# A change to a kernel

A Trainium2 kernel in raw Bass. Each change is traced through the code before it is run; then its result is given, and at the end why.

## The inputs

From the reference program:

~~~python
kernel_name = 'mk_seq_postln_d1_jaxref_r4_386a6e'
_drawn_inputs = setup_inputs
def setup_inputs(seed: int=0):
    np.random.seed(seed)
    _w = jnp.asarray
    def _L0_attn_setup():
        import jax, jax.numpy as jnp
        import numpy as np
        B, N, D = (2, 1024, 512)
        H, DH, W = (8, 128, 128)
        SCALE = 8.0
        def _l2norm(t):
            return t / jnp.maximum(jnp.linalg.norm(t, axis=-1, keepdims=True), 1e-12)
        key = jax.random.key(seed)
        ks = jax.random.split(key, 5)
        return {'x': jax.random.normal(ks[0], (B, N, D), jnp.float32), 'Wq': jax.random.normal(ks[1], (H * DH, D), jnp.float32) * 0.02, 'Wkv': jax.random.normal(ks[2], (2 * H * DH, D), jnp.float32) * 0.02, 'q_scale': jnp.ones((DH,), jnp.float32), 'k_scale': jnp.ones((DH,), jnp.float32), 'Wg': jax.random.normal(ks[3], (H, D), jnp.float32) * 0.02, 'bg': jnp.zeros((H,), jnp.float32), 'Wo': jax.random.normal(ks[4], (D, H * DH), jnp.float32) * 0.02}
    _L0_attn_in = _L0_attn_setup()
    def _L0_ffn_setup():
        import jax, jax.numpy as jnp
        import numpy as np
        B, S, DIM = (2, 512, 512)
        INTER = 256
        E = 8
        K = 2
        N_SHARED = 1
        ROUTE_SCALE = 1.0
        key = jax.random.key(seed)
        ks = jax.random.split(key, 8)
        s_in = 1.0 / np.sqrt(DIM)
        s_hid = 1.0 / np.sqrt(INTER)
        return {'x': jax.random.normal(ks[0], (B, S, DIM), dtype=jnp.float32), 'gate_w': jax.random.normal(ks[1], (E, DIM), dtype=jnp.float32) * s_in, 'w1': jax.random.normal(ks[2], (E, INTER, DIM), dtype=jnp.float32) * s_in, 'w2': jax.random.normal(ks[3], (E, DIM, INTER), dtype=jnp.float32) * s_hid, 'w3': jax.random.normal(ks[4], (E, INTER, DIM), dtype=jnp.float32) * s_in, 'ws1': jax.random.normal(ks[5], (N_SHARED * INTER, DIM), dtype=jnp.float32) * s_in, 'ws2': jax.random.normal(ks[6], (DIM, N_SHARED * INTER), dtype=jnp.float32) * s_hid, 'ws3': jax.random.normal(ks[7], (N_SHARED * INTER, DIM), dtype=jnp.float32) * s_in}
    _L0_ffn_in = _L0_ffn_setup()
    _d = {'L0_attn_x': _L0_attn_in['x'], 'L0_attn_Wq': _L0_attn_in['Wq'], 'L0_attn_Wkv': _L0_attn_in['Wkv'], 'L0_attn_q_scale': _L0_attn_in['q_scale'], 'L0_attn_k_scale': _L0_attn_in['k_scale'], 'L0_attn_Wg': _L0_attn_in['Wg'], 'L0_attn_bg': _L0_attn_in['bg'], 'L0_attn_Wo': _L0_attn_in['Wo'], 'L0_ffn_gate_w': _L0_ffn_in['gate_w'], 'L0_ffn_w1': _L0_ffn_in['w1'], 'L0_ffn_w2': _L0_ffn_in['w2'], 'L0_ffn_w3': _L0_ffn_in['w3'], 'L0_ffn_ws1': _L0_ffn_in['ws1'], 'L0_ffn_ws2': _L0_ffn_in['ws2'], 'L0_ffn_ws3': _L0_ffn_in['ws3']}
    _x0 = _d['L0_attn_x']
    _d['L0_attn_x'] = jax.random.normal(jax.random.fold_in(jax.random.key(seed), 1), (4, 1024, 512), dtype=_x0.dtype)
    del _x0
    return _d
def setup_inputs(seed=0):
    import zlib
    import numpy as np
    out = dict(_drawn_inputs(seed))
    spreads = {'L0_attn_q_scale': (1.0, 0.6), 'L0_attn_k_scale': (1.0, 0.6), 'L0_attn_bg': (0.0, 0.8)}
    factors = {'L0_attn_Wq': 2.705, 'L0_attn_Wg': 5.837}
    for name, (base, spread) in spreads.items():
        noise = np.random.default_rng([zlib.crc32(name.encode()), seed]).standard_normal(out[name].shape)
        drawn = base * np.exp(spread * noise) if base else spread * noise
        out[name] = jnp.asarray(drawn.astype(out[name].dtype))
    for name, factor in factors.items():
        out[name] = (out[name] * factor).astype(out[name].dtype)
    return out
~~~

## The kernel

This version passes the check below. Parts that the changes do not touch are left out, as marked.

~~~python
from contextlib import ExitStack
import concourse.bass as bass
from concourse import mybir
ALU = mybir.AluOpType
ACT = mybir.ActivationFunctionType
F32 = mybir.dt.float32
F32R = mybir.dt.float32r
BF16 = mybir.dt.bfloat16
U32 = mybir.dt.uint32
I32 = mybir.dt.int32
AX_X = mybir.AxisListType.X
P = 128
D = 512
DC = D // P
H = 8
T = 4096
NT = T // P
BLOCKS = 8
E = 8
I = 256
# ... lines 21 to 23 left out
GRP = 512
HPG = GRP // P
NX = (2 * T + E * (P - 1)) // P
NX += NX % 2
S1 = 12
G = 2
NG = NT // G
SLOTS = E * T + NX * P
NQ = NX + NT
NCOL = 3 * H * P + H + E
DG = D + E
NSC = 2 * NT
RS = 24
# ... lines 37 to 44 stand in the diff
        def sbuf(stack, name, shape, dt=F32):
            return stack.enter_context(nc.sbuf_tensor(name, shape, dt))
        bank = [ctx.enter_context(nc.psum_tensor(f"bank{i}", [P, GRP], F32)) for i in range(8)]
        psA, psS, psT, psO, psY = bank[0:2], bank[2:4], bank[4:6], bank[6], bank[7]
        ident = sbuf(ctx, "ident", [P, P])
        rstd = sbuf(ctx, "rstd", [P, 1])
        nhalf = sbuf(ctx, "nhalf", [P, HPG])
# ... lines 52 to 95 left out
        kTh = sbuf(sa, "kTh", [P, 2, H, P], F32R)
# ... lines 97 to 102 left out
        pT = sbuf(sa, "pT", [P, HPG, 2 * P])
# ... lines 104 to 110 left out
        xr = sbuf(sa, "xr", [P, 2, DG])
# ... lines 112 to 115 left out
        flag = sbuf(sa, "flag", [P, NT // 2])
        mask = sbuf(sa, "mask", [P, 3, P])
        ssum = sbuf(sa, "ssum", [P, HPG])
        ssmax = sbuf(sa, "ssmax", [P, HPG])
        rnorm = sbuf(sa, "rnorm", [P, HPG])
# ... lines 121 to 126 left out
        gs = sbuf(sa, "gs", [P, H])
        stage = [pp[:, :, :].rearrange("p h (a c) -> p (h a c)", c=GRP // 2).rearrange("p (c n) -> p c n", n=GRP),
                 passing_k[:, :, :]]
        stage += [passing[:, i, :, :] for i in range(4)]
        sa.close()
        sb = ExitStack()
        s3 = ExitStack()
# ... lines 134 to 140 stand in the diff
        rs2 = sbuf(s3, "rs2", [P, 2, 2])
        nm2 = sbuf(s3, "nm2", [P, 2, 2])
        s3.close()
        s1 = ExitStack()
        sbuf(s1, "to_the_low_parts", [P, E, DC, GRP])
        w13_f = [sbuf(s1, f"w13_f{e}", [P, DC, GRP]) for e in range(E)]
        s1.close()
# ... lines 148 to 151 left out
        bx = sbuf(sb, "bx", [P, 4, D])
# ... lines 153 to 157 left out
        eo = sbuf(sb, "eo", [P, 2, D])
        w2e = sbuf(sb, "w2e", [P, E, IC, GRP])
        jx = sbuf(sb, "jx", [P, NX, E])
        jp128 = sbuf(sb, "jp128", [P, NX])
        idx_u = sbuf(sb, "idx_u", [P, NX], U32)
        dst_u = sbuf(sb, "dst_u", [P, NX], U32)
        slot_f = sbuf(sb, "slot_f", [P, 2, NX])
        slot_w = sbuf(sb, "slot_w", [P, NX])
        expert_of = sbuf(sb, "expert_of", [P, NX], I32)
# ... lines 167 to 174 left out
        sbuf(sb, "to_the_shared_low_part", [P, 3 * H * P // 2 - NX * (E + 7) - 14 * E])
        sh13l = sbuf(sb, "sh13l", [P, DC, GRP], F32R)
        sbuf(sb, "to_the_end_of_xr", [P, 2, DG])
        bx2 = sbuf(sb, "bx2", [P, 1, D])
# ... lines 179 to 182 left out
        kv_clear = sem("kv_clear")
# ... lines 184 to 232 left out
        x2_out = [sem(f"x2_out{i}") for i in range(2)]
# ... lines 234 to 257 left out
        tx_s = sem("tx_s")
# ... lines 259 to 261 left out
        sil_s = sem("sil_s")
        g_s = sem("g_s")
        tg_s = sem("tg_s")
        gt_s = sem("gt_s")
        eo_s = sem("eo_s")
        res_s2 = sem("res_s2")
        wres_s = sem("wres_s")
# ... lines 269 to 275 stand in the diff
        fmv = sem("fmv")
        fve = sem("fve")
        frs = sem("frs")
        fnm = sem("fnm")
        o_s = sem("o_s")
        o_out = [sem(f"o_out{i}") for i in range(2)]
        turns = {e.engine: sem(f"turns{n}") for n, e in enumerate((nc.sync, nc.gpsimd, nc.vector, nc.tensor))}
# ... lines 283 to 302 left out
        def stages(s, middle):
            return (middle or s < NT), (middle or 1 <= s <= NT), (middle or s >= 2)
        def kind(q):
            return None if q < 0 or q >= NQ else "ex" if S1 <= q < S1 + NX else "sh"
        def row(q, q0):
            return q - S1 if kind(q0) == "ex" else q if q0 < S1 else q - NX
        def interior(q):
            return S1 + 4 <= q < S1 + NX - 4
        def taken(q, q0):
            return (res_s2 if kind(q0) == "sh" else wres_s), row(q, q0) + 1
        def stored(q, q0):
            return (eo_out if kind(q0) == "sh" else exo_out)[q0 % 2], 8 * (row(q, q0) - q0 % 2) + 16
        def place(q0):
            return (q0 + 2) % 4 if kind(q0) == "ex" else row(q0, q0) % 5
        def rows_of(q0):
            b = place(q0)
            return bx[:, b, :] if b < 4 else bx2[:, b - 4, :]
        def landed(q, q0):
            if kind(q0) == "ex":
                return bxg_in[place(q0)], 4 * (row(q, q0) - q0 % 4) + 16
            return bx_in[place(q0)], 16 * (row(q, q0) // 5 + 1)
        def place_free(q, q0):
# ... lines 325 to 331 stand in the diff
            with eng.Fori((S1 + 4) // 4, (S1 + NX - 4) // 4) as i:
                for k in range(4):
                    step(4 * i + k, S1 + 4 + k)
            for q in range(S1 + NX - 4, NQ + 1):
                step(q, q)
        PAIRS = NT // 2
        FIRST = S1 + NX
        SLOT_Q = S1 - 3
        EARLY = S1 // 2
        ORDER = [6, 0, 7, 1, 8, 9, 2, 10, 3, 11, 4, 12, 5, 13, 14, 15]
        AT = [3, 4, 5, 6, 7, 8, 10, 11, 12, 13, 14, 15, 16, 17, 18, 20]
        assert sorted(ORDER) == list(range(PAIRS))
        assert all(c < EARLY or at >= 2 * c + 2 - S1 for c, at in zip(ORDER, AT))
        AFTER = range(PAIRS, PAIRS + 2)
        def pair_at(q0):
# ... lines 347 to 355 stand in the diff
            for n in range(NW):
                if n >= 6:
                    sp.wait_ge(w_lo, n - 5)
                if n < 6:
                    c0 = [0, H * P, GRP, H * P + GRP, 2 * H * P, 2 * H * P + GRP][n]
                    src = wqkvT[:, c0:c0 + GRP].rearrange("(c p) n -> p c n", p=P)
                else:
                    src = woT[(n - 6) * HPG * P:(n - 5) * HPG * P, :].rearrange("(c p) n -> p c n", p=P)
                sp.dma_start(stage[n % 6], src).then_inc(w_in[n % 6], 16)
            def weights(e):
                src = w13T[e, :, :].rearrange("(c p) n -> p c n", p=P)
                sp.dma_start(w13_f[e][:, :, :], src).then_inc(w13_in[e], 16)
            def load(q, q0):
                sp.dma_start(rows_of(q0), x2_d[row(q, q0) * P:(row(q, q0) + 1) * P, :]).then_inc(bx_in[place(q0)], 16)
# ... lines 370 to 376 stand in the diff
                if middle or s + 1 < NT:
                    if middle or s >= 1:
                        sp.wait_ge(x_lo, s)
                        settled(sp)
# ... lines 381 to 394 stand in the diff
            in_steps(sp, step)
            sp.wait_ge(proj, 7 * NT)
            sp.wait_ge(x_lo, NT + 1)
            sp.wait_ge(ss_s, 4 * NT)
            for q in range(3):
                load(q, q)
            weights(0)
            weights(1)
            store_rows(NT - 2, 0)
            sp.wait_ge(sim_s, 4 * NT)
            sp.dma_start(sh2[:, :, :], w2T[E, :, :].rearrange("(c p) n -> p c n", p=P)).then_inc(sh2_in, 16)
# ... lines 406 to 408 left out
            store_rows(NT - 1, 1)
            sp.wait_ge(wo_s, 2 * NT)
            load(4, 4)
            def load_pair(n):
                b, c = n % 4, ORDER[n]
                if n >= 4:
                    sp.wait_ge(o_s, 2 * (n - 4) + 2)
                for dst, src in ((ga, eo_d), (gb, eo_d[T:2 * T, :])):
# ... lines 417 to 425 stand in the diff
                    sp.wait_ge(o_s, 2 * n + k + 1)
                    sp.dma_start(out[(2 * c + k) * P:(2 * c + k + 1) * P, :], oo[:, n % 2, k, :]).then_inc(o_out[n % 2], 16)
            def combine(n):
                if 2 <= n:
                    store_pair(n - 2)
                if n + 2 < PAIRS:
                    load_pair(n + 2)
            def step(q, q0):
                par = q0 % 2
                for k in ((5, 6) if q0 == 3 else (q0 + 3,)):
                    if kind(k) == "sh":
                        sp.wait_ge(*place_free(k, k))
                        load(k, k)
# ... lines 439 to 445 stand in the diff
                        sp.wait_ge(eo_out[i], 16 * S1 // 2)
                    sp.wait_ge(h_s, FIRST)
                    load_pair(0)
                    load_pair(1)
                if pair_at(q0) is not None:
                    combine(pair_at(q0))
            tile_steps(sp, step)
            for n in AFTER:
                combine(n)
            for q in o_out:
                sp.wait_ge(q, 16 * NT // 2)
        @block.gpsimd
        def _(pool):
# ... lines 459 to 468 left out
            pool.memset(empty[:, :, 0], float(2 * T)).then_inc(tok0, 1)
# ... lines 470 to 478 left out
            pool.affine_select(out=ident[:, :], in_=ident[:, :], compare_op=ALU.not_equal, fill=1.0, base=0,
                               pattern=[[-1, P]], channel_multiplier=1).then_inc(consts, 1)
            pool.affine_select(out=mask[:, 1, :], in_=mask[:, 1, :], compare_op=ALU.is_ge, fill=-BIG, base=0,
                               pattern=[[-1, P]], channel_multiplier=1).then_inc(consts, 1)
            pool.affine_select(out=mask[:, 0, :], in_=mask[:, 0, :], compare_op=ALU.is_ge, fill=-BIG, base=0,
                               pattern=[[1, P]], channel_multiplier=-1).then_inc(consts, 1)
            for i in range(0, NT // 2, BLOCKS // 2):
                pool.memset(flag[:, i:i + 1], -BIG).then_inc(consts, 1)
            def group_constants():
                pool.iota(rec[:, :, :, 0], pattern=[[P, G], [T, 2]], base=0, channel_multiplier=1,
                          allow_small_or_imprecise_dtypes=True).then_inc(rec_id, 1)
                pool.iota(rec_last[:, :, :, 0], pattern=[[P, G], [T, 2]], base=T - G * P, channel_multiplier=1,
# ... lines 491 to 493 left out
                pool.iota(rev[:, :], pattern=[[-1, E]], base=E, channel_multiplier=0,
                          allow_small_or_imprecise_dtypes=True).then_inc(route_const, 1)
                pool.iota(e_base[:, :], pattern=[[T, E]], base=0, channel_multiplier=0,
                          allow_small_or_imprecise_dtypes=True).then_inc(route_const, 1)
                pool.iota(carry[:, :], pattern=[[T, E]], base=0, channel_multiplier=0,
                          allow_small_or_imprecise_dtypes=True).then_inc(route_const, 1)
                pool.wait_ge(route_const, 6)
                pool.affine_select(out=tri[:, :], in_=tri[:, :], compare_op=ALU.is_ge, fill=0.0, base=-1,
                                   pattern=[[1, P]], channel_multiplier=-1).then_inc(route_const, 1)
            def table_constants():
                pool.wait_ge(wo_s, 2 * NT)
                pool.iota(jx[:, :, :], pattern=[[1, NX], [0, E]], base=0, channel_multiplier=0,
                          allow_small_or_imprecise_dtypes=True).then_inc(b_const, 1)
# ... lines 507 to 513 stand in the diff
            def scatter_records(g, tiles):
                last = isinstance(g, int) and g == NG - 1
                slots, records = (slot_last, rec_last) if last else (slot_u, rec)
                pool.wait_ge(rt, slots_at(g))
                if not last:
                    pool.wait_ge(rec_id, g + 1)
                settled(pool)
                for t in tiles:
                    for k in range(2):
                        pool.indirect_dma_start(out=slot_d,
                                                out_offset=bass.IndirectOffsetOnAxis(slots[:, k, t:t + 1], 0),
                                                in_=records[:, t, k, :], in_offset=None).then_inc(scat, 16)
            def next_ids(g):
                pool.wait_ge(scat, 32 * G * (g + 1))
                settled(pool)
                pool.tensor_scalar(rec[:, :, :, 0], rec[:, :, :, 0], float(G * P), None, ALU.add).then_inc(rec_id, 1)
# ... lines 530 to 534 left out
            def normalise(u, g):
                pool.wait_ge(gs_s, 2 * u + g + 1)
                pool.wait_ge(exp_s, 2 * u + g + 1)
                pool.tensor_tensor(pp[:, g * HPG:(g + 1) * HPG, :], pp[:, g * HPG:(g + 1) * HPG, :],
                                   gs[:, g * HPG:(g + 1) * HPG].unsqueeze(2).to_broadcast([P, HPG, 2 * P]),
# ... lines 540 to 543 left out
            def step(s, j, middle=False, group=None):
# ... lines 545 to 556 left out
                if middle or s + 1 < NT:
# ... lines 558 to 569 left out
            row_power(NT - 2)
            normalise(NT - 1, 0)
            normalise(NT - 1, 1)
            next_ids(NG - 3)
            row_power(NT - 1)
# ... lines 575 to 583 left out
            pool.indirect_dma_start(out=slot_t[0:NX, :], out_offset=None, in_=slot_d.rearrange("(r c) a -> r (c a)", c=P),
                                    in_offset=bass.IndirectOffsetOnAxis(blk_u[0:NX, 0:1], 0)).then_inc(tok_in, 16)
            def gather(q, q0):
# ... lines 587 to 589 left out
                pool.tensor_copy(idxc[:, b, :], idx_u[:, bass.ds(row(q, q0), 1)]).then_inc(idxc_s, 1)
                pool.wait_ge(idxc_s, row(q, q0) + 1)
                settled(pool)
                pool.indirect_dma_start(out=bx[:, b, :], out_offset=None, in_=x2_d,
                                        in_offset=bass.IndirectOffsetOnAxis(idxc[:, b, :], 0)).then_inc(bxg_in[b], 16)
            def scatter_results(q, q0):
                par = q0 % 2
                if q0 >= S1 + 2:
                    pool.wait_ge(*stored(q - 2, q0 - 2))
                    settled(pool)
                pool.tensor_copy(dstc[:, par, :], dst_u[:, bass.ds(row(q, q0), 1)]).then_inc(dstc_s, 1)
                pool.wait_ge(*taken(q, q0))
# ... lines 602 to 609 stand in the diff
                pool.tensor_tensor(ga[:, b, :, :], ga[:, b, :, :], gb[:, b, :, :], ALU.add).then_inc(gab_s, 1)
            def pair_power(n):
                pool.wait_ge(fve, n + 1)
                if n >= 2:
                    pool.wait_ge(o_s, 2 * n - 2)
                pool.tensor_tensor(rs2[:, n % 2, :], ve2[:, :], nhalf[:, 0:2], ALU.pow).then_inc(frs, 1)
            def step(q, q0):
                if kind(q0 + 3) == "ex":
# ... lines 618 to 624 stand in the diff
                if q0 in (5, SLOT_Q, SLOT_Q + 1):
                    weight_low(max(0, q0 - SLOT_Q + 6) if q0 > 5 else 0)
                if q0 == FIRST + 2:
                    add_pair(0)
                if pair_at(q0) is not None:
                    n = pair_at(q0)
                    if n + 1 < PAIRS:
# ... lines 632 to 635 left out
        def _(act):
# ... lines 637 to 641 left out
            def weight_high(n):
                act.wait_ge(w_in[n % 6], 16 * (n // 6 + 1))
                if n < 6:
                    c0 = QKV_COLS[W_LOADS[n]]
                    dst = wh[:, :, c0:c0 + GRP]
                else:
                    act.wait_ge(w_lo, 6)
                    dst = woh[:, (n - 6) * HPG:(n - 5) * HPG, 0:D]
                act.activation(dst, stage[n % 6], ACT.Copy).then_inc(w_hi, 1)
            weight_high(0)
            act.wait_ge(wg_in, 32)
            act.activation(wh[:, :, 3 * H * P:3 * H * P + H], wgs[:, 0, :, :], ACT.Copy)
            act.wait_ge(gate_centred, 1)
            act.activation(wh[:, :, 3 * H * P + H:NCOL], wgs[:, 1, :, :], ACT.Copy).then_inc(wg_split, 1)
            weight_high(1)
            def weight_hi(e):
                act.wait_ge(w13_in[e], 16)
                act.activation(w13h[:, e, :, :], w13_f[e][:, :, :], ACT.Copy).then_inc(f_hi, 1)
            def split_b(q, q0):
                par = q0 % 2
                act.wait_ge(tx_s, q + 1)
                if q0 >= 2:
                    act.wait_ge(h_s, q - 1)
                act.activation(bh[:, par, :, :], bank[par][:, :], ACT.Copy).then_inc(bx_hi, 1)
            def squares(s, j, n, first=False):
                act.wait_ge(proj, projected(s, PROJ_QK[j]))
                if not first:
                    act.wait_ge(ss_s, n)
                act.activation(sq[:, :], psA[j % 2][:, :], ACT.Square).then_inc(sq_s, 1)
            def heads_T(u, g, par, middle):
# ... lines 672 to 677 stand in the diff
                if not middle and u == 0 and g == 0:
                    act.wait_ge(w_lo, NW)
                act.activation(kTh[:, par, g * HPG:(g + 1) * HPG, :], psT[1][:, :], ACT.Copy).then_inc(qk_hi, 1)
            def exps(u, g):
                act.wait_ge(nmx_s, 2 * u + g + 1)
                for h in range(g * HPG, (g + 1) * HPG):
                    ins = act.activation(pp[:, h, :], pp[:, h, :], ACT.Exp, bias=nmx[:, h:h + 1],
                                         accum_out=esum[:, h:h + 1])
                ins.then_inc(exp_s, 1)
            def p_T(u, g, first):
                for b in range(2):
# ... lines 689 to 691 left out
                    act.activation(pT[:, 2 * b:2 * b + 2, :], psT[b][:, :], ACT.Copy).then_inc(ptev, 1)
            def o_high(u, g, first):
# ... lines 694 to 696 left out
                act.activation(oh[:, g * HPG:(g + 1) * HPG, :], psO[:, :], ACT.Copy).then_inc(o_hi, 1)
            def v_copy(s, g, par, wait):
# ... lines 699 to 701 left out
                if g == 0:
                    act.activation(vv[:, par, 0:HPG, :], psA[0][:, :], ACT.Copy).then_inc(v_s, 1)
                    return
                act.activation(vv[:, par, HPG:HPG + 2, :], psA[1][:, 0:GRP // 2], ACT.Copy)
                act.wait_ge(proj, projected(s, "v2"))
                act.activation(vv[:, par, HPG + 2:H, :], psY[:, 0:GRP // 2], ACT.Copy).then_inc(v_s, 1)
# ... lines 708 to 715 left out
            def step(s, j, middle=False, group=None):
# ... lines 717 to 746 left out
                if u_first:
                    act.wait_ge(wog_s, 1)
                    act.activation(woh[:, :, D:DG], psO[:, 0:H * E].rearrange("p (h e) -> p h e", e=E), ACT.Copy)\
# ... lines 750 to 760 left out
            def turned(q, q0):
                par = q0 % 2
                act.wait_ge(tg_s, q + 1)
                if q0 >= 2:
                    act.wait_ge(eo_s, q - 1)
                act.activation(gT[:, par, :, :], bank[4 + par][:, 0:I], ACT.Copy).then_inc(gt_s, 1)
            def silu(q, q0):
# ... lines 768 to 771 left out
                act.activation(gg[:, par, :], bank[2 + par][:, 0:I], ACT.Silu).then_inc(sil_s, 1)
            act.wait_ge(sh_in, 16)
            act.wait_ge(proj, 7 * NT)
            act.wait_ge(x_lo, NT + 1)
            act.activation(sh13h[:, :, :], sh_raw[:, :, :], ACT.Copy).then_inc(f_hi, 1)
            u = NT - 1
# ... lines 778 to 808 left out
            def step(q, q0):
                par = q0 % 2
                if q0 + 1 < NQ:
                    split_b(q + 1, q0 + 1)
                turned(q - 1, q0 - 1)
                if q0 < NQ:
                    silu(q, q0)
                if kind(q0 - 1) == "ex":
                    act.wait_ge(eo_s, q)
# ... lines 818 to 823 stand in the diff
                    act.wait_ge(wo_s, 2 * NT)
                if q0 in (3, 4):
                    for e in (2 * q0 - 2, 2 * q0 - 1):
                        act.dma_start(w13_f[e][:, :, :], w13T[e, :, :].rearrange("(c p) n -> p c n", p=P))\
                           .then_inc(w13_in[e], 16)
                if 5 <= q0 < 9:
                    for e in (2 * q0 - 10, 2 * q0 - 9):
# ... lines 831 to 838 left out
        def _(pe):
            def turn_tokens(q, q0):
# ... lines 841 to 844 left out
                for c in range(DC):
                    mm = pe.transpose(bank[par][:, c * P:(c + 1) * P], rows_of(q0)[:, c * P:(c + 1) * P], ident[:, :])
                mm.then_inc(tx_s, 1)
            def expert_at(j):
                settled(pe)
                return nc.values_load(expert_of[0:1, bass.ds(j, 1)], engines=[mybir.EngineType.PE], min_val=0,
                                      max_val=E - 1, skip_runtime_bounds_check_because="it is a count cut off at E - 1")
            def hidden(q, q0):
# ... lines 853 to 858 left out
                if q0 == S1:
                    pe.wait_ge(f_lo, E + 1)
                    pe.wait_ge(experts_s, 1)
                if kind(q0) == "ex":
                    e = expert_at(row(q, q0))
                    hi, lo = (w[:, bass.ds(e, 1), :, :].rearrange("p a c n -> p (a c) n") for w in (w13h, w13l))
                else:
                    hi, lo = sh13h[:, :, :], sh13l[:, :, :]
                for c in range(DC):
                    for k, (a, b) in enumerate(((bh, hi), (bh, lo), (bl, hi))):
                        mm = pe.matmul(bank[2 + par][:, :], a[:, par, c, :], b[:, c, :], start=(c == 0 and k == 0),
                                       stop=(c == DC - 1 and k == 2))
                mm.then_inc(h_s, 1)
            def turn_g(q, q0):
# ... lines 873 to 876 left out
                for m in range(IC):
                    mm = pe.transpose(bank[4 + par][:, m * P:(m + 1) * P], gg[:, par, m * P:(m + 1) * P], ident[:, :])
                mm.then_inc(tg_s, 1)
            def expert_out(q, q0):
# ... lines 881 to 886 left out
                if q0 == S1:
                    pe.wait_ge(w2_in, 16 * E)
                if kind(q0) == "ex":
                    w2 = w2e[:, bass.ds(expert_at(row(q, q0)), 1), :, :].rearrange("p a c n -> p (a c) n")
                else:
                    w2 = sh2[:, :, :]
                for m in range(IC):
                    mm = pe.matmul(bank[6 + par][:, :], gT[:, par, m, :], w2[:, m, :], start=(m == 0), stop=(m == IC - 1))
                mm.then_inc(eo_s, 1)
# ... lines 896 to 950 left out
            def turn_qk(u, g, first):
                for b in range(2):
# ... lines 953 to 957 left out
                    for h in range(HPG):
# ... lines 959 to 961 left out
            def scores(u, g, first):
                pe.wait_ge(trev, 4 * u + 2 * g + 2)
                if first and g == 0:
                    pe.wait_ge(kv_clear, 2)
                for b in range(2):
                    if not (first and g == 0):
                        pe.wait_ge(masked, 8 * u + 4 * (g - 1) + 2 * b + 2)
                    for hh in range(2):
                        h = g * HPG + 2 * b + hh
                        for k, (a, w) in enumerate(((qTh, kTh), (qTh, kTl), (qTl, kTh))):
# ... lines 972 to 974 left out
            def turn_p(u, g):
                pe.wait_ge(pn_s, 2 * u + g + 1)
                for b in range(2):
# ... lines 978 to 981 left out
                    for hh in range(2):
                        for k in range(2):
                            mm = pe.transpose(psT[b][:, (2 * hh + k) * P:(2 * hh + k + 1) * P],
                                              pp[:, g * HPG + 2 * b + hh, k * P:(k + 1) * P], ident[:, :])
                    mm.then_inc(pt_s, 1)
            def values(u, g, first):
# ... lines 988 to 993 left out
                for hh in range(HPG):
                    for k in range(2):
                        mm = pe.matmul(psO[:, hh * P:(hh + 1) * P], vv[:, k, g * HPG + hh, :],
                                       pT[:, hh, k * P:(k + 1) * P], start=(k == 0), stop=(k == 1))
                mm.then_inc(pv_s, 1)
            def project_out(w, first, last=False, group=None):
# ... lines 1000 to 1007 left out
                if group is not None:
                    count_choices(group, psA[1][:, DG - D // 2:])
                for out, cols in ((psA[1][:, 0:DG - D // 2], slice(D // 2, DG)), (psY[:, 0:D // 2], slice(0, D // 2))):
# ... lines 1011 to 1053 left out
            u = NT - 1
# ... lines 1055 to 1062 left out
            pe.wait_ge(masked, 8 * NT)
# ... lines 1064 to 1072 left out
            pe.wait_ge(ptev, 4 * NT)
            turn_g(0, 0)
            pe.wait_ge(rt, routed(NG - 2, 17))
            pe.wait_ge(res_s, 2 * NT - 1)
# ... lines 1077 to 1079 left out
            pe.wait_ge(o_lo, 2 * NT)
            expert_out(0, 0)
            pe.wait_ge(res_s, 2 * NT)
            expert_out(1, 1)
            def step(q, q0):
                if q0 == SLOT_Q:
                    pe.wait_ge(tok_in, 16)
                    pe.wait_ge(gt_s, q0 - 1)
                    rows = slot_t[0:NX, :].rearrange("j (p a) -> j p a", a=2)
                    for n in range(2):
                        pe.transpose(bank[4 + q0 % 2][:, I + n * NX:I + (n + 1) * NX], rows[:, :, n], ident[0:NX, 0:NX])\
# ... lines 1091 to 1096 left out
                if q0 == 3:
                    pe.wait_ge(gt_s, 2)
                    count_choices(NG - 1, bank[4 + q0 % 2][:, I:GRP])
# ... lines 1100 to 1102 left out
        def _(dve):
            dve.memset(vv[:, 1, :, :], 0.0).then_inc(kv_clear, 1)
            def weight_low(n):
# ... lines 1106 to 1109 left out
                else:
                    hi, lo = (q[:, (n - 6) * HPG:(n - 5) * HPG, 0:D] for q in (woh, wol))
                dve.tensor_tensor(lo, stage[n % 6], hi.bitcast(F32), ALU.subtract).then_inc(w_lo, 1)
            dve.wait_ge(gate_sum, 1)
            dve.scalar_tensor_tensor(out=wgs[:, 1, :, :], in0=psO[:, 0:E].unsqueeze(1).to_broadcast([P, DC, E]),
                                     scalar=-1.0 / D, in1=wgs[:, 1, :, :], op0=ALU.mult, op1=ALU.add)\
# ... lines 1116 to 1129 left out
            def split_b(q, q0):
                par = q0 % 2
                dve.wait_ge(bx_hi, q + 1)
                dve.tensor_tensor(bl[:, par, :, :].rearrange("p c n -> p (c n)"), bank[par][:, :],
                                  bh[:, par, :, :].rearrange("p c n -> p (c n)").bitcast(F32), ALU.subtract)\
                   .then_inc(bx_lo, 1)
            def sums(s, j, first=False):
# ... lines 1137 to 1140 left out
                dve.tensor_reduce(ssum[:, :], sq[:, :].rearrange("p (h d) -> p h d", d=P), AX_X, ALU.add)\
# ... lines 1142 to 1146 left out
            def scale(s, j, attn_on):
# ... lines 1148 to 1151 left out
                dve.tensor_tensor(qkn[:, j, :].rearrange("p (h d) -> p h d", d=P),
                                  psA[j % 2][:, :].rearrange("p (h d) -> p h d", d=P),
                                  rnorm[:, :].unsqueeze(2).to_broadcast([P, HPG, P]), ALU.mult).then_inc(scaled, 1)
            def heads_low(u, g, upar, first):
                heads = slice(g * HPG, (g + 1) * HPG)
# ... lines 1157 to 1165 left out
                dve.tensor_tensor(kTl[:, upar, heads, :].rearrange("p h d -> p (h d)"), psT[1][:, :],
                                  kTh[:, upar, heads, :].rearrange("p h d -> p (h d)").bitcast(F32), ALU.subtract)\
                   .then_inc(trev, 1)
            def mask_max(u, g, upar, first):
                for b in range(2):
# ... lines 1171 to 1175 left out
                    for hh in range(2):
                        h = g * HPG + 2 * b + hh
                        dve.tensor_tensor_reduce(
                            pp[:, h, :], psS[b][:, hh * 2 * P:(hh + 1) * 2 * P],
                            mask[:, 1 - upar:3 - upar, :].rearrange("p k j -> p (k j)"), 1.0, -3e38, ALU.add, ALU.max,
                            mx[:, h:h + 1]).then_inc(masked, 1)
                dve.wait_ge(masked, 8 * u + 4 * g + 4)
                dve.tensor_scalar(nmx[:, g * HPG:(g + 1) * HPG], mx[:, g * HPG:(g + 1) * HPG], -1.0, None, ALU.mult)\
                   .then_inc(nmx_s, 1)
            def gate_scale(u, g, first):
                c = slice(g * HPG, (g + 1) * HPG)
# ... lines 1187 to 1189 left out
                dve.scalar_tensor_tensor(out=gden[:, c], in0=ez[:, c], scalar=1.0, in1=esum[:, c],
                                         op0=ALU.add, op1=ALU.mult).then_inc(gden_s, 1)
# ... lines 1192 to 1195 left out
            def o_low(u, g):
                dve.wait_ge(o_hi, 2 * u + g + 1)
                dve.tensor_tensor(ol[:, g * HPG:(g + 1) * HPG, :].rearrange("p h d -> p (h d)"), psO[:, :],
                                  oh[:, g * HPG:(g + 1) * HPG, :].rearrange("p h d -> p (h d)").bitcast(F32),
                                  ALU.subtract).then_inc(o_lo, 1)
            def add_gate(s, par, first=False, early=False):
# ... lines 1202 to 1204 left out
                dve.tensor_tensor(zb[:, :], psY[:, GRP // 2:GRP // 2 + H], bgb[:, :], ALU.add)
                if not early:
                    dve.wait_ge(lg_read, s - 1)
                dve.tensor_copy(xr[:, par, D:DG], psY[:, GRP // 2 + H:GRP // 2 + H + E]).then_inc(z_read, 1)
            def first_tile():
# ... lines 1210 to 1219 left out
                dve.memset(kTh[:, 1, :, :].bitcast(F32), 0.0)
                dve.memset(kTl[:, 1, :, :].bitcast(F32), 0.0).then_inc(kv_clear, 1)
                dve.wait_ge(consts, 8)
            def layernorm_stats(src, n, bn, m, v, prev):
# ... lines 1224 to 1230 left out
                dve.tensor_scalar(vareps[:, :], mv[:, 1:2], EPS, None, ALU.add).then_inc(v, 1)
            def add_rows(w, par, half):
                if half == 0:
# ... lines 1234 to 1236 left out
                    dve.tensor_tensor(xr[:, par, D // 2:DG], psA[1][:, 0:DG - D // 2], xr[:, par, D // 2:DG], ALU.add)\
                       .then_inc(res_s, 1)
                else:
                    dve.wait_ge(wo_s, 2 * w + 2)
                    dve.tensor_tensor(xr[:, par, 0:D // 2], psY[:, 0:D // 2], xr[:, par, 0:D // 2], ALU.add)\
                       .then_inc(res_s, 1)
            def row_stats(w, par, w_first):
                dve.wait_ge(res_s, 2 * w + 2)
                layernorm_stats(xr[:, par, 0:D], w, bn_s, mv_s, ve_s, None if w_first else rstd_s)
            def finish_rows(w, par, t):
                dve.wait_ge(rstd_s, w + 1)
                dve.tensor_scalar(xr[:, par, :], xr[:, par, :], mv[:, 0:1], rstd[:, 0:1], ALU.subtract, ALU.mult)\
                   .then_inc(x2_s, 1)
                dve.wait_ge(x2_s, w + 1)
                dve.tensor_copy(logits[:, t, :], xr[:, par, D:DG]).then_inc(lg_read, 1)
# ... lines 1252 to 1263 left out
            def route_choose(g, first=False, last=False):
# ... lines 1265 to 1270 left out
                chained(dve.tensor_reduce(r_m[:, :], scores_e[:, :, :], AX_X, ALU.add), g, 1)
                chained(dve.reciprocal(r_m[:, :], r_m[:, :]), g, 2)
                chained(dve.tensor_tensor(scores_e[:, :, :], scores_e[:, :, :], per_tile(r_m[:, :]), ALU.mult), g, 3)
                for k, (src, chosen) in enumerate(((scores_e, first_e), (left, second_e))):
# ... lines 1275 to 1281 left out
                    if k == 0:
                        chained(dve.scalar_tensor_tensor(out=left[:, :, :], in0=chosen[:, :, :], scalar=-2.0,
                                                         in1=scores_e[:, :, :], op0=ALU.mult, op1=ALU.add), g, 9)
                chained(dve.tensor_tensor(both_e[:, :, :], first_e[:, :, :], second_e[:, :, :], ALU.add), g, 15)
            def route_rank(g, count, n):
                dve.wait_ge(counts, n)
                chained(dve.tensor_tensor(rank[:, :, :], count[:, 0:G * E].rearrange("p (t e) -> p t e", e=E),
                                          per_expert(carry[:, :]), ALU.add), g, 16)
                chained(dve.tensor_tensor(carry[:, :], count[:, G * E:G * E + E], carry[:, :], ALU.add), g, 17)
            def route_slots(g, n=20, dst=slot_u):
                for k, chosen in enumerate((first_e, second_e)):
                    chained(dve.tensor_tensor(work[:, :, :], rank[:, :, :], chosen[:, :, :], ALU.mult), g, n + 2 * k)
                    chained(dve.tensor_reduce(slot_w4[:, k, :], work[:, :, :], AX_X, ALU.add), g, n + 1 + 2 * k)
                chained(dve.tensor_copy(dst[:, :, :], slot_w4[:, :, :]), g, n + 4)
            def step(s, j, middle=False, group=None):
# ... lines 1297 to 1311 left out
                if out_on:
                    add_rows(w, par, 0)
                    if j == 1 and group is not None:
                        route_rank(group, psA[1][:, DG - D // 2:], group + 1)
# ... lines 1316 to 1334 left out
                if u_first:
                    dve.wait_ge(wog_hi, 1)
                    dve.tensor_tensor(wol[:, :, D:DG], psO[:, 0:H * E].rearrange("p (h e) -> p h e", e=E),
                                      woh[:, :, D:DG].bitcast(F32), ALU.subtract).then_inc(wog_lo, 1)
# ... lines 1339 to 1348 left out
            def set_mask(s, i, first=False):
                if not first:
                    dve.wait_ge(masked, 8 * (s - 1))
                dve.tensor_scalar(mask[:, 2, :], mask[:, 0, :], flag[:, bass.ds(i, 1)], None, ALU.add)\
                   .then_inc(mask_s, 1)
                dve.wait_ge(mask_s, i + 1)
            in_steps(dve, step)
            def gate_hidden(q, q0):
                par = q0 % 2
                dve.wait_ge(sil_s, q + 1)
                dve.tensor_tensor(gg[:, par, :], bank[2 + par][:, I:2 * I], gg[:, par, :], ALU.mult).then_inc(g_s, 1)
# ... lines 1360 to 1372 stand in the diff
            add_rows(u - 1, 0, 1)
            row_stats(u - 1, 0, False)
            heads_low(u, 1, u % 2, False)
            mask_max(u, 0, u % 2, False)
            finish_rows(u - 1, 0, 0)
            mask_max(u, 1, u % 2, False)
# ... lines 1379 to 1389 left out
            route_rank(NG - 2, psA[1][:, DG - D // 2:], NG - 1)
# ... lines 1391 to 1405 left out
            def place_blocks():
                dve.wait_ge(b_const, 4)
                then(dve.tensor_tensor(small[:, 0, :], carry[:, :], e_base[:, :], ALU.subtract))
                then(dve.tensor_scalar(small_i[:, 0, :], small[:, 0, :], float(P - 1), None, ALU.add))
                then(dve.tensor_scalar(small_i[:, 1, :], small_i[:, 0, :], 7, None, ALU.arith_shift_right))
                then(dve.tensor_copy(small[:, 1, :], small_i[:, 1, :]))
                then(dve.tensor_tensor_scan(small[:, 2, :], ones_e[:, :], small[:, 1, :], 0.0, ALU.mult, ALU.add))
                then(dve.tensor_scalar(small[:, 3, :], small[:, 1, :], -1.0, float(T // P), ALU.mult, ALU.add))
                then(dve.tensor_scalar(small[:, 4, :], small[:, 2, :], jp[:, 0:1], None, ALU.is_le))
                then(dve.tensor_tensor(small[:, 5, :], small[:, 4, :], small[:, 3, :], ALU.mult))
                then(dve.tensor_reduce(blk_f[:, 0:1], small[:, 5, :], AX_X, ALU.add))
                then(dve.tensor_tensor(blk_f[:, 1:2], blk_f[:, 0:1], jp[:, 0:1], ALU.add))
                dve.tensor_copy(blk_u[:, 0:1], blk_f[:, 1:2]).then_inc(blk_s, 1)
            def place_experts():
                then(dve.tensor_tensor(jx[:, :, :], jx[:, :, :], small[:, 2, :].unsqueeze(1).to_broadcast([P, NX, E]),
                                       ALU.is_ge))
                then(dve.tensor_reduce(slot_f[:, 0, :], jx[:, :, :], AX_X, ALU.add))
                dve.tensor_scalar(expert_of[:, :], slot_f[:, 0, :], float(E - 1), None, ALU.min).then_inc(experts_s, 1)
            def slot_contents():
                b = bank[4 + SLOT_Q % 2]
                dve.wait_ge(experts_s, 1)
                dve.wait_ge(tok_turned, 2)
                then(dve.tensor_copy(slot_f[:, 0, :], b[:, I:I + NX]))
                then(dve.tensor_copy(slot_w[:, :], b[:, I + NX:I + 2 * NX]))
                then(dve.scalar_tensor_tensor(out=slot_f[:, 1, :], in0=slot_f[:, 0, :], scalar=float(2 * T),
                                              in1=jp128[:, :], op0=ALU.is_ge, op1=ALU.mult))
                then(dve.tensor_tensor(slot_f[:, 1, :], slot_f[:, 0, :], slot_f[:, 1, :], ALU.add))
                then(dve.tensor_copy(dst_u[:, :], slot_f[:, 1, :]))
                then(dve.tensor_scalar(slot_f[:, 1, :], slot_f[:, 0, :], float(T), float(T), ALU.is_ge, ALU.mult))
                then(dve.tensor_tensor(slot_f[:, 0, :], slot_f[:, 0, :], slot_f[:, 1, :], ALU.subtract))
                dve.tensor_scalar(idx_u[:, :], slot_f[:, 0, :], float(T - 1), None, ALU.min).then_inc(idx_s, 1)
            def total(n):
# ... lines 1438 to 1449 stand in the diff
                        dve.wait_ge(fmv, m)
                    dve.bn_stats(bn6[:, :], z[:, k, :]).then_inc(fbn, 1)
                    dve.wait_ge(fbn, m + 1)
                    dve.bn_aggr(mv2[:, b, k, :], bn6[:, :]).then_inc(fmv, 1)
                dve.wait_ge(fmv, 2 * n + 2)
                if n > 0:
                    dve.wait_ge(frs, n)
                dve.tensor_scalar(ve2[:, :], mv2[:, b, :, 1], EPS, None, ALU.add).then_inc(fve, 1)
# ... lines 1458 to 1469 left out
            def step(q, q0):
                if q0 == SLOT_Q:
                    slot_contents()
                if q0 + 1 < NQ:
                    split_b(q + 1, q0 + 1)
                if q0 == 3:
# ... lines 1476 to 1482 stand in the diff
                    place_blocks()
                if q0 == 4:
                    place_experts()
                if 5 <= q0 < 10:
                    weight_lo(q0 - 4)
                if pair_at(q0) is not None:
# ... lines 1489 to 1493 left out
def kernel(**inputs):
# ... lines 1495 to 1499 left out
    x = a["L0_attn_x"].reshape(T, D)
# ... lines 1501 to 1503 left out
    laid = {
        "x": x,
        "xT": _np.pad(x.T, ((0, 0), (0, P))),
        "wqkvT": _np.concatenate([a["L0_attn_Wq"], a["L0_attn_Wkv"]], axis=0).T,
        "woT": a["L0_attn_Wo"].T,
        "wo": a["L0_attn_Wo"],
        "wgT": a["L0_attn_Wg"].T,
# ... lines 1511 to 1513 left out
        "gateT": a["L0_ffn_gate_w"].T,
# ... lines 1515 to 1519 left out
    for name in _INS:
        arr = _np.ascontiguousarray(laid[name])
        arrays[f"in_{name}"] = arr
        args.append(nc.dram_tensor(f"in_{name}", arr.shape, _mybir.dt.from_np(arr.dtype), kind="ExternalInput").ap())
    out = nc.dram_tensor("out_0", (T, D), F32, kind="ExternalOutput").ap()
# ... lines 1525 to 1527 left out
~~~

## The check

Each version is built for the chip and then run in the instruction-level simulator with its race detector on. The run must end, and the outputs must be finite and agree with the reference within bounds. A version can fail by a data race, a semaphore race, a deadlock, NaN or inf, wrong values, a read of memory that it has not written, or a refusal by the build. The simulator fills memory that was never written with NaN and refuses most reads of bytes that still belong to an earlier tile.

## Change 1, to the kernel above

~~~diff
--- before.py
+++ after.py
@@ -37,8 +37,8 @@
 def block_kernel(nc, x, xT, wqkvT, woT, wo, wgT, bg, qs, ks, gateT, w13T, w2T, out):
     x2_d = nc.dram_tensor("x2_d", [T, D], F32, kind="Internal").ap()
     slot_d = nc.dram_tensor("slot_d", [SLOTS, 2], F32, kind="Internal").ap()
-    eo_d = nc.dram_tensor("eo_d", [2 * T + NX * P, D], F32, kind="Internal").ap()
-    z_d = nc.dram_tensor("z_d", [T, D], F32, kind="Internal").ap()
+    eo_d = nc.dram_tensor("eo_d", [2 * T + P, D], F32, kind="Internal").ap()
+    zero_d = nc.dram_tensor("zero_d", [P, D], F32, kind="Internal").ap()
     with ExitStack() as ctx:
         def sem(name):
             return ctx.enter_context(nc.semaphore(name))
@@ -134,7 +134,6 @@
         zs = sbuf(s3, "zs", [P, NT - S1, D])
         ga = sbuf(s3, "ga", [P, 4, 2, D])
         gb = sbuf(s3, "gb", [P, 4, 2, D])
-        zl = sbuf(s3, "zl", [P, 4, 2, D])
         oo = sbuf(s3, "oo", [P, 2, 2, D])
         ve2 = sbuf(s3, "ve2", [P, 2])
         mv2 = sbuf(s3, "mv2", [P, 2, 2, 2])
@@ -269,7 +268,8 @@
         eo_out = [sem(f"eo_out{i}") for i in range(2)]
         exo_out = [sem(f"exo_out{i}") for i in range(2)]
         g_in = [sem(f"g_in{i}") for i in range(4)]
-        z_in = [sem(f"z_in{i}") for i in range(4)]
+        zero_in = sem("zero_in")
+        zero_out = sem("zero_out")
         gab_s = sem("gab_s")
         y_s = sem("y_s")
         fbn = sem("fbn")
@@ -325,7 +325,7 @@
             if kind(q0) == "ex" and q0 >= S1 + 4:
                 return tx_s, q - 3
             before = max(p for p in range(q0) if place(p) == place(q0))
-            return (res_s2, row(before, before) + 1) if kind(before) == "sh" else (tx_s, before + 1)
+            return (res_s2, row(before, before) + 1) if before < S1 else (tx_s, before + 1)
         def tile_steps(eng, step):
             for q in range(3, S1 + 4):
                 step(q, q)
@@ -347,9 +347,9 @@
             return AT.index(q0 - FIRST) if q0 - FIRST in AT else None
         def z_of(n):
             c = ORDER[n]
-            return zl[:, n % 4, :, :] if c < EARLY else zs[:, 2 * c - S1:2 * c - S1 + 2, :]
-        def zl_loads(n):
-            return sum(1 for m in range(n % 4, n + 1, 4) if ORDER[m] < EARLY)
+            return ga[:, n % 4, :, :] if c < EARLY else zs[:, 2 * c - S1:2 * c - S1 + 2, :]
+        def lates(n):
+            return sum(1 for c in ORDER[:n + 1] if c >= EARLY)
         @block.sync
         def _(sp):
             sp.dma_start(xt[:, 0, :, :], xT[:, 0:P].rearrange("(c p) n -> p c n", p=P)).then_inc(xt_in[0], 16)
@@ -370,7 +370,9 @@
             def store_rows(w, par):
                 sp.wait_ge(x2_s, w + 1)
                 settled(sp)
-                sp.dma_start(x2_d[bass.ds(w * P, P), :], xr[:, par, 0:D]).then_inc(x2_out[par], 16)
+                for dst in (x2_d, eo_d):
+                    sp.dma_start(dst[bass.ds(w * P, P), :], xr[:, par, 0:D]).then_inc(x2_out[par], 16)
+                sp.dma_start(eo_d[bass.ds(w * P + T, P), :], zero_d).then_inc(zero_out, 16)
             def step(s, j, middle=False, group=None):
                 par = j % 2
                 proj_on, attn_on, out_on = stages(s, middle)
@@ -381,14 +383,20 @@
                     sp.dma_start(xt[:, 1 - par, :, :],
                                  xT[:, bass.ds((s + 1) * P, P)].rearrange("(c p) n -> p c n", p=P))\
                       .then_inc(xt_in[1 - par], 16)
+                if not middle and s == 2:
+                    sp.wait_ge(zero_in, 16)
+                    sp.dma_start(eo_d[2 * T:2 * T + P, :], zero_d).then_inc(zero_out, 16)
                 if out_on:
                     store_rows(s - 2, par)
                 if middle or s >= 2:
-                    sp.wait_ge(x2_out[par], 16 * (s // 2) if not middle else 8 * (s - par))
+                    sp.wait_ge(x2_out[par], 32 * (s // 2) if not middle else 16 * (s - par))
                     settled(sp)
                 sp.dma_start(xr[:, par, 0:D], x[bass.ds(s * P, P), :]).then_inc(xr_in[par], 16)
                 if not middle and s == 0:
                     sp.dma_start(wo_n[:, :, :], wo.rearrange("(c p) k -> p c k", p=P)).then_inc(wo_n_in, 16)
+                if not middle and s == 1:
+                    sp.wait_ge(kv_clear, 2)
+                    sp.dma_start(zero_d.rearrange("p (h d) -> p h d", d=P), kTh[:, 1, 0:HPG, :].bitcast(F32)).then_inc(zero_in, 16)
                 if not middle and s == 2:
                     sp.wait_ge(wog_s, 1)
                     sp.dma_start(sh_raw[:, :, :], w13T[E, :, :].rearrange("(c p) n -> p c n", p=P)).then_inc(sh_in, 16)
@@ -417,9 +425,6 @@
                     sp.dma_start(dst[:, b, :, :],
                                  src[c * 2 * P:(c + 1) * 2 * P, :].rearrange("(t p) n -> p t n", p=P))\
                       .then_inc(g_in[b], 16)
-                if c < EARLY:
-                    sp.dma_start(zl[:, b, :, :], z_d[c * 2 * P:(c + 1) * 2 * P, :].rearrange("(t p) n -> p t n", p=P))\
-                      .then_inc(z_in[b], 16)
             def store_pair(n):
                 c = ORDER[n]
                 for k in range(2):
@@ -439,7 +444,7 @@
                 if 1 <= q0 <= S1:
                     for k in ((0, 1, 2) if q0 == 3 else (q0 - 1,)):
                         sp.wait_ge(*taken(k, k))
-                        sp.dma_start(z_d[k * P:(k + 1) * P, :], eo[:, k % 2, :]).then_inc(eo_out[k % 2], 16)
+                        sp.dma_start(eo_d[k * P:(k + 1) * P, :], eo[:, k % 2, :]).then_inc(eo_out[k % 2], 16)
                 if q0 == FIRST + 2:
                     for i in range(2):
                         sp.wait_ge(exo_out[i], 16 * NX // 2)
@@ -507,7 +512,7 @@
                 pool.memset(ones_e[:, :], 1.0).then_inc(b_const, 1)
                 pool.iota(jp[:, :], pattern=[[0, E]], base=0, channel_multiplier=1,
                           allow_small_or_imprecise_dtypes=True).then_inc(b_const, 1)
-                pool.iota(jp128[:, :], pattern=[[P, NX]], base=0, channel_multiplier=1,
+                pool.iota(jp128[:, :], pattern=[[0, NX]], base=0, channel_multiplier=1,
                           allow_small_or_imprecise_dtypes=True).then_inc(b_const, 1)
             def slots_at(g):
                 return routed(g, RS - 2 if isinstance(g, int) and g == NG - 1 else RS)
@@ -602,8 +607,12 @@
                 settled(pool)
                 pool.wait_ge(dstc_s, row(q, q0) + 1)
                 settled(pool)
+                if q0 == S1:
+                    pool.wait_ge(zero_out, 16 * (NT + 1))
+                    for i in eo_out:
+                        pool.wait_ge(i, 16 * S1 // 2)
                 pool.indirect_dma_start(out=eo_d, out_offset=bass.IndirectOffsetOnAxis(dstc[:, par, :], 0),
-                                        in_=eo[:, par, :], in_offset=None).then_inc(exo_out[par], 16)
+                                        in_=eo[:, par, :], in_offset=None, compute_op=ALU.add).then_inc(exo_out[par], 16)
             def add_pair(n):
                 b = n % 4
                 pool.wait_ge(g_in[b], 32 * (n // 4) + 32)
@@ -618,7 +627,7 @@
                     if q0 + 3 == S1:
                         pool.wait_ge(idx_s, 1)
                         for i in x2_out:
-                            pool.wait_ge(i, 16 * NT // 2)
+                            pool.wait_ge(i, 32 * NT // 2)
                     gather(q + 3, q0 + 3)
                 if kind(q0 - 1) == "ex":
                     scatter_results(q - 1, q0 - 1)
@@ -672,6 +681,8 @@
                 act.wait_ge(tr_s, 4 * u + 2 * g + 1)
                 if middle or u >= 1:
                     act.wait_ge(sim_s, 4 * (u - 1) + 2 * g + 2)
+                if not middle and u == 1 and g == 0:
+                    act.wait_ge(zero_in, 16)
                 act.activation(qTh[:, g * HPG:(g + 1) * HPG, :], psT[0][:, :], ACT.Copy, scale=qks[:, 0:1])\
                    .then_inc(qk_hi, 1)
                 act.wait_ge(tr_s, 4 * u + 2 * g + 2)
@@ -818,6 +829,9 @@
                     act.wait_ge(*stored(q - 3, q0 - 3))
                     act.activation(eo[:, 1 - par, :], bank[6 + 1 - par][:, :], ACT.Copy,
                                    scale=slot_w[:, bass.ds(row(q - 1, q0 - 1), 1)]).then_inc(wres_s, 1)
+                if q0 - 1 >= FIRST:
+                    act.wait_ge(eo_s, q)
+                    act.activation(zs[:, q0 - 1 - FIRST, :], bank[6 + 1 - par][:, :], ACT.Copy).then_inc(res_s2, 1)
                 if 3 <= q0 < 3 + E - 1:
                     weight_hi(q0 - 2)
                 if q0 == 3:
@@ -1360,13 +1374,9 @@
             def add_residual(q, q0):
                 par = q0 % 2
                 dve.wait_ge(eo_s, q + 1)
-                if q0 < S1:
-                    if q0 >= 2:
-                        dve.wait_ge(*stored(q - 2, q0 - 2))
-                    dst = eo[:, par, :]
-                else:
-                    dst = zs[:, q0 - FIRST, :]
-                dve.tensor_tensor(dst, bank[6 + par][:, :], rows_of(q0), ALU.add).then_inc(res_s2, 1)
+                if q0 >= 2:
+                    dve.wait_ge(*stored(q - 2, q0 - 2))
+                dve.tensor_tensor(eo[:, par, :], bank[6 + par][:, :], rows_of(q0), ALU.add).then_inc(res_s2, 1)
             u = NT - 1
             heads_low(u, 0, u % 2, False)
             add_rows(u - 1, 0, 0)
@@ -1438,12 +1448,10 @@
                 b = n % 2
                 z = z_of(n)
                 dve.wait_ge(gab_s, n + 1)
-                if ORDER[n] < EARLY:
-                    dve.wait_ge(z_in[n % 4], 16 * zl_loads(n))
-                else:
+                if ORDER[n] >= EARLY:
                     dve.wait_ge(res_s2, 2 * ORDER[n] + 2)
-                dve.tensor_tensor(z, z, ga[:, n % 4, :, :], ALU.add).then_inc(y_s, 1)
-                dve.wait_ge(y_s, n + 1)
+                    dve.tensor_tensor(z, z, ga[:, n % 4, :, :], ALU.add).then_inc(y_s, 1)
+                    dve.wait_ge(y_s, lates(n))
                 for k in range(2):
                     m = 2 * n + k
                     if m > 0:
@@ -1476,7 +1484,7 @@
                     route_rank(NG - 1, bank[4 + q0 % 2][:, I:], NG)
                 if q0 < NQ:
                     gate_hidden(q, q0)
-                if kind(q0 - 1) == "sh":
+                if q0 - 1 < S1:
                     add_residual(q - 1, q0 - 1)
                 if q0 == 3:
                     route_slots(NG - 1, 18, slot_last)
~~~

### Trace

1. Hunks in order.
- `eo_d` shrinks to `2 * T + P` rows, `z_d` goes, `zero_d` is new.
- `zl` goes, so `oo` and later s3 tensors move down 16 KiB; `z_in` becomes `zero_in` and `zero_out`.
- `place_free` takes `res_s2` only for `before < S1`.
- `z_of` gives `ga` for early pairs; `lates` counts `y_s`.
- `store_rows` issues three DMAs; `x2_out` thresholds double; pad rows and `zero_d` are filled.
- Early results go to `eo_d`, not `z_d`.
- `jp128` loses its P step; the scatter gains `compute_op=ALU.add` and waits at `q0 == S1`.
- ACT waits `zero_in` at u = 1, and writes `zs` for late tiles; DVE's residual add is kept for `q0 < S1`.

2. Who writes `zero_d` before its first read? SP at s = 1 waits `kv_clear` 2, which follows the memsets of `kTh[:, 1]` and `kTl[:, 1]`. The DMA copies `kTh[:, 1, 0:HPG, :].bitcast(F32)`, 4 x 128 = 512 columns, with no cast. SP waits `zero_in` 16 at s = 2 before any read of `zero_d`. The overwrite of those four heads is heads_T at u = 1, g = 0, and ACT waits `zero_in` 16 there. The source is protected on both sides.

3. Counts. NT = 32. Each parity has 16 stores of two DMAs: 16 * 2 * 16 = 512 = `32 * NT // 2`. At s = 2 one store of parity 0 has been issued, 32 = `32 * (2 // 2)`; a middle trip s = 10 has five, 160 = `16 * (10 - 0)`. The final s = 31 waits 32 * 15 = 480, stores w = 1..29. `zero_out` gets 32 zero-row DMAs and one for the pad rows, 33 * 16 = 528 = `16 * (NT + 1)`. Only the full total is waited on, so mixed completions are harmless. All three agree.

4. Are early rows of `eo_d` ordered against their second write? Row block k first gets x2 in `store_rows(k)`. SP waits `x2_out` through w = 29 before it leaves the attention loop, and blocks 0..11 are rewritten later from `eo`. The scatter of the first expert tile waits `x2_out` 512 in the gather branch at q0 = 9, then `zero_out` 528 and `eo_out` 96 each. S1 = 12 gives six stores per parity, 96. Thus initial contents have landed before any accumulate; every accumulated row is written, pad rows included.

5. Late tiles. ACT waits `eo_s` q, meaning expert_out(q-1) is complete, then copies `bank[6 + 1 - par]` to `zs[:, q0 - 1 - FIRST, :]`. First trip q0 = FIRST + 1 writes index 0, last q0 = NQ writes 19; `zs` holds NT - S1 = 20. `eo_s` for tile FIRST comes after the PE's hidden work on expert tiles, and MATMULs complete in program order, so old weight readers at low addresses are finished. Copy from PSUM to SBUF in F32 is legal on ACT.

6. Does `res_s2` with two incrementing engines become ambiguous? DVE supplies counts 1..12. The scatters need `eo_out` 96, which follows SP's `taken(11)`, and ACT's expert work waits for those scatters through `stored`; ACT's 13th increment lies after them. For late pair c, DVE waits 2c + 2; for c = 15 that is 32 = 12 + 20. No cycle appears: ACT's copy in a step needs PE work fed by DVE's `split_b` and `gate_hidden`, both ahead of the pair in DVE's step.

7. `place_free`: late shared tiles now leave `bx` after the transpose, so `tx_s` before + 1 is the last printed reader's count. The DVE read of `rows_of(q0)` stays for q0 < 12, where `res_s2` is still used. PE's own bank wait in expert_out is left out.

8. Combine. Early pairs use `ga`, holding x2 + shared + first expert, plus `gb` added by pool. `load_pair(n)` waits `o_s` `2 * (n - 4) + 2`, after the pair in that slot is output. Late pairs add `zs`; ORDER starts 6, 0, 7, so `lates` gives 1, 1, 2, matching one `y_s` increment per late pair. The sums are right.

9. Now the pad rows under accumulate. `slot_contents` forms dst = slot + (slot >= 2T) * jp128. An empty slot holds `float(2 * T)` from `empty`. Formerly jp128 was j * 128 + p, so each block j had its own 128 pad rows. With `pattern=[[0, NX]]` it is p, so partition p of every block with an empty slot names row 8192 + p. Inside one DMA the indices stay unique. Do two DMAs share them?

10. NX is (8192 + 1016) // 128 = 71, made even: 72. Used blocks number at most 71, and with eight counts averaging 1024 they come to about 68. For j past all experts, blk = j + 256 - used, at or above 256, in the never-scattered empty part of `slot_d`. Blocks about 68..71 are therefore all padding, and consecutive: each adds into rows 8192..8319. Partial blocks also share rows with other experts' partial blocks, though usually not adjacent ones.

11. Is scatter 71 ordered after scatter 70? The pool waits `stored(q - 2, q0 - 2)`, `taken(q, q0)` and `dstc_s`. The first covers the other DMA of the same parity, block 69. `taken` is `wres_s`, whose ACT producer waits `stored(q - 3, q0 - 3)` in its step numbering, again the tile two back. Nothing printed waits for `exo_out` of block 70 on the other parity. Both DMAs read, add and write the same 128 rows. The Trainium skill's DMA page says two DMAs on the same queue or engine are not ordered, and that an accumulating DMA beside another access to the same bytes needs the earlier DMA's semaphore. Two unordered read-modify-writes of rows 8192..8319 remain.

12. Do these bytes matter to the output? `load_pair` reads only rows below 2T, so values stay right and finite; the exposure is the race alone. In the kernel before, adjacent scatters hit disjoint rows, so its clean result fits a check by actual addresses.

13. Forecast: init, `zs`, semaphores and values hold. The one open fault is the overlap of accumulating scatters of neighbouring all-padding blocks, expected as a data race. The doubt is whether the detector compares indirect destinations on one queue.

Verdict before the run: it fails with a data race (chance of passing: 42 in 100).

### Result

The version failed with a data race.

~~~text
RaceCondition: Single-core race (core 0)
READ(eo_d) without proper synchronization with prior op WRITE(eo_d) that updates exo_out1 to 544, but this READ only waited on exo_out1 >= 528. Both are SDMA packets (numbered per (queue, engine) ring, over the whole run, in the order their producers registered them): prior is packet #205 on SWDGE queue 0 (qPoolDynamic) engine 2; current is packet #206 on SWDGE queue 0 (qPoolDynamic) engine 2: same ring (engine 2), but no packet from #205 up to (not including) #206 carries DMB, and a bit on the later packet itself orders nothing before it. Remedy: DMB on the earlier packet (or one between them [cut]
Prior Instruction I-1086 :  PL DMACopy out=[dt.float32@eo_d_set:[[512, 8320], [1, 512]]] in=[dt.float32@eo_set+512:[[1024, 128], [1, 512]], dt.uint32@dstc_set+1:[[8, 128], [1, 1]], R[Pool_last_index_1084]] queue=qPoolDynamic mode=Copy oob_is_err=True cce_op=AluOpType.add single_packet=False ant_dge_precooked=False  update:S[exo_out1]+=16
Current Instruction I-1096 :  PL DMACopy out=[dt.float32@eo_d_set:[[512, 8320], [1, 512]]] in=[dt.float32@eo_set:[[1024, 128], [1, 512]], dt.uint32@dstc_set:[[8, 128], [1, 1]], R[Pool_last_index_1094]] queue=qPoolDynamic mode=Copy oob_is_err=True cce_op=AluOpType.add single_packet=False ant_dge_precooked=False  update:S[exo_out0]+=16
~~~

## Trying a fix

Step 11 found this fault. `exo_out1` 544 is the 34th odd-parity scatter, block 67; the current scatter on `exo_out0` is block 68, whose program counted only to 528, block 65. Waiting for the preceding block's `stored` count orders every shared pad row.

~~~diff
--- before.py
+++ after.py
@@ -607,4 +607,6 @@
                 settled(pool)
                 pool.wait_ge(dstc_s, row(q, q0) + 1)
+                if q0 > S1:
+                    pool.wait_ge(*stored(q - 1, q0 - 1))
                 settled(pool)
                 if q0 == S1:
~~~

Each accumulating scatter now starts after the previous one's full 16 increments, so pad rows are never read beside an unfinished write. For block 68 the new count is 8 * (67 - 1) + 16 = 544. The wait names a DMA already issued, so no cycle arises, and the next increment of that semaphore follows it on Pool. The remaining risk is a later hidden race, in the late `zs` copies or the moved `oo`. Chance of passing: 82 in 100.

The patched version passed the check.

The run confirms that waiting for the preceding block's scatter removes the reported race and exposes no further fault; the patched version was not run on a chip. The patch cures the fault. It gives up the overlap of two neighbouring scatters, even where both blocks are full and share no row, because padding is known only at run time. With it, the `stored(q - 2, q0 - 2)` wait is implied for expert tiles after the first two.

## Why change 1 failed

The deciding rule is on the Trainium skill's DMA page: an accumulate reads its destination and writes it later, so an earlier access to the same bytes needs its completion semaphore first. A shared ring does not put a later read after an earlier write. Before the change, plain writes to separate rows for each block made the wait two blocks back sufficient.

On a chip additions to those rows could be lost. However, `load_pair` reads only rows below 2T, so the output would not change; not run.

The trace in hindsight. The forecast was right. Step 11 decided it, with the shared rows of step 9. Recounted: 71 rounded to 72 blocks, 512 for `x2_out`, 528 for `zero_out`, 96 for `eo_out`, 20 slices of `zs`; all stand. Step 10's "about 68" was an estimate from average counts; the message puts the first reported pair at blocks 67 and 68, and whether block 67 is partial or wholly padding is not shown. Step 7 left PE's own wait to left-out lines. The result settles step 13's doubt: the checker does compare indirect destinations on one queue. The pass of the patched version supports steps 3 to 8 as far as this check reaches.

To carry over. When scatters turn from plain writes into accumulates and their padding rows are merged, work out which in-flight DMAs can now name the same row, and check that the waits cover every one of them, here the immediately preceding DMA too, and not only the one of the same parity.
